# A change to a kernel

A Trainium2 kernel in Tile for eight cores. Each change is traced through the code before it is run; then its result is given, and at the end why.

## The inputs

From the reference program:

~~~python
kernel_name = 'mk_macaron_d1_jaxref_r8_d9d753'
~~~

The reference program's inputs, by name, type and shape, before any split over the cores:

~~~text
L0_attn_x: bfloat16 [32, 256, 128]
L0_attn_Wq: bfloat16 [128, 128]
L0_attn_Wk: bfloat16 [128, 128]
L0_attn_Wv: bfloat16 [128, 128]
L0_attn_Wo: bfloat16 [128, 128]
L0_attn_bo: bfloat16 [128]
L0_ffn_ln1_g: bfloat16 [128]
L0_ffn_ln1_b: bfloat16 [128]
L0_ffn_Wqkv: bfloat16 [128, 384]
L0_ffn_Wproj: bfloat16 [128, 128]
L0_ffn_ln2_g: bfloat16 [128]
L0_ffn_ln2_b: bfloat16 [128]
L0_ffn_Wgate: bfloat16 [128, 8]
L0_ffn_W1: bfloat16 [8, 128, 512]
L0_ffn_b1: bfloat16 [8, 512]
L0_ffn_W2: bfloat16 [8, 512, 128]
L0_ffn_b2: bfloat16 [8, 128]
~~~

## The kernel

This version passes the check below. Parts that the changes do not touch are left out, as marked.

~~~python
import math
import ml_dtypes
import numpy as np
import concourse.bass as bass
from concourse import mybir
from concourse.kernels.custom_comms.mesh import tile_mesh_allgather_device
dt = mybir.dt
AF = mybir.ActivationFunctionType
ALU = mybir.AluOpType
AX = mybir.AxisListType
F32, F16, BF16 = dt.float32, dt.float16, dt.bfloat16
GROUP = [list(range(8))]
EPS = 1e-5
CAPACITY = 2048.0
def input_shard_spec():
    return {}
def _f32_consts():
    p = np.arange(128)
    f = (p % 64) // 8 % 4
    inv = (1.0 / 10000.0 ** (np.arange(0, 8, 2, dtype=np.float32) / np.float32(8.0))).astype(np.float32)
    ang = np.arange(256, dtype=np.float32)[None, :] * inv[f][:, None]
    cos, sin = np.cos(ang), np.sin(ang)
    sc = np.float32(1.0 / math.sqrt(8.0))
    expw = np.tile(8.0 - np.arange(8, dtype=np.float32), (128, 1))
    return np.concatenate([cos * sc, sin * sc, cos, sin, expw], axis=1).astype(np.float32)
def _bf16_consts():
    p = np.arange(128)
    ident = np.eye(128)
    tri = (p[:, None] <= p[None, :]).astype(np.float64)
    ones = np.ones((128, 128))
    return np.concatenate([ident, tri, ones], axis=1).astype(ml_dtypes.bfloat16)
BIG = 60000.0
def _f16_consts():
    sel = np.zeros((128, 4, 2, 64))
    for hp in range(2):
        sel[48 + hp, :, hp, :] = 1.0
    r = np.arange(64)
    sel[64:, :, :] = BIG * np.eye(64)[:, None, None, :]
    tq = np.zeros((128, 64))
    tk = np.zeros((128, 64))
    tq[64:] = -BIG * (r[None, :] < r[:, None])
    tk[64:] = -BIG * (r[None, :] > r[:, None])
    return np.concatenate([sel.reshape(128, 512), tq, tk], axis=1).astype(np.float16)
# ... lines 44 to 46 left out
    def __init__(self, prio, gen, t, last):
        self.prio, self.gen, self.t, self.last, self.req = prio, gen, t, last, None
class Order:
    HOP, TABLE, BIAS = 0.2, 1.3, 0.15
    def __init__(self, tokens):
        self.free = {"pe": 0.0, "act": 0.0, "dve": 0.0, "pool": 0.0, "sp": 0.0}
        self.tokens = {k: [(0.0, f"{k}{i}") for i in range(n)] for k, n in tokens.items()}
        self.procs, self.cur, self.table = [], None, None
    def spawn(self, prio, gen):
        c = self.cur
        p = Proc(prio, gen, c.t if c else 0.0, c.last if c else None)
        self.procs.append(p)
        self.step(p, None)
    def step(self, p, value):
        keep, self.cur = self.cur, p
        try:
            p.req = p.gen.send(value)
        except StopIteration:
            self.procs.remove(p)
        self.cur = keep
    def delay(self, d):
        self.cur.t += d
    def fire(self, ev):
        ev.t = self.cur.t
    def put(self, token):
        self.tokens[token.rstrip("0123456789")].append((self.cur.t, token))
    def run(self):
        while self.procs:
            moved = True
            while moved:
                moved = False
                for p in list(self.procs):
                    if isinstance(p.req, Event) and p.req.t is not None:
                        p.t = max(p.t, p.req.t)
                        p.req = None
                        self.step(p, None)
                        moved = True
            best = None
            for p in self.procs:
                if p.req is None or isinstance(p.req, Event):
                    continue
                fastest = None
                for opt in p.req if isinstance(p.req, list) else (p.req,):
                    eng, d, tok, table = (opt + (None, None))[:4]
                    start = max(p.t + (0.0 if p.last == eng else self.HOP), self.free[eng])
                    if tok:
                        if not self.tokens[tok]:
                            continue
                        start = max(start, min(self.tokens[tok])[0] + self.HOP)
                    end = start + d + (self.BIAS if eng == "dve" else 0.0)
                    if fastest is None or end < fastest[0]:
                        fastest = (end, start, eng, d, tok, table)
                if fastest and (best is None or (fastest[1], p.prio) < best[0]):
                    best = ((fastest[1], p.prio), p) + fastest[2:]
            if best is None:
                assert not self.procs, [(p.prio, p.gen.__name__) for p in self.procs]
                return
            (start, _), p, eng, d, tok, table = best
            if table and table != self.table:
                self.table = table
                d += self.TABLE
            got = eng
            if tok:
                got = min(self.tokens[tok])
                self.tokens[tok].remove(got)
                got = got[1]
            p.t = self.free[eng] = start + d
            p.last = eng
            self.step(p, got)
def kernel(tc, ins, outs):
    nc = tc.nc
    V, S, G, T = nc.vector, nc.scalar, nc.gpsimd, nc.tensor
    out = outs[0]
    PS = bass.MemoryType.PSUM
    cf_d = nc.inline_tensor(_f32_consts(), name="cf32")
    cb_d = nc.inline_tensor(_bf16_consts(), name="cbf16")
    rk_d = nc.inline_tensor(
        np.repeat((np.arange(8)[None, :] < np.arange(8)[:, None]).astype(np.float32), 8, axis=1), name="rkmask"
    )
    ch_d = nc.inline_tensor(_f16_consts(), name="cf16")
    with (
        tc.manual_schedule(engines={mybir.EngineType.PE, mybir.EngineType.Activation, mybir.EngineType.DVE, mybir.EngineType.Pool}),
        tc.tile_pool(name="const", bufs=1) as cp,
        tc.tile_pool(name="state", bufs=1) as sp,
        tc.tile_pool(name="work", bufs=1) as wp,
        tc.tile_pool(name="small", bufs=3) as mp,
        tc.tile_pool(name="psum", bufs=1, space=PS) as psp,
    ):
        cb = cp.tile([128, 128 * 3], BF16, name="cb")
        nc.scalar.dma_start(out=cb[:], in_=cb_d[:, :])
        xin = [cp.tile([128, 4, 128], BF16, name=f"xin{j}") for j in range(2)]
        pid = nc.sync.partition_id()
        def load_x(j):
            xd = ins["L0_attn_x"][bass.ds(pid * 2 + 16 * j, 2), :, :].rearrange("b (q p) d -> p (b q) d", p=128)
            nc.sync.dma_start(out=xin[j][:], in_=xd)
        load_x(0)
        rows = cp.tile([36, 128], BF16, name="rows")
        for i, k in enumerate(["L0_ffn_ln1_g", "L0_ffn_ln1_b", "L0_ffn_ln2_g", "L0_ffn_ln2_b"]):
            nc.sync.dma_start(out=rows[32 + i : 33 + i, :], in_=ins[k][:].rearrange("(o d) -> o d", o=1))
        nc.sync.dma_start(out=rows[0:32, :], in_=ins["L0_ffn_b1"][:, :].rearrange("e (c f) -> (e c) f", f=128))
        wqkv = cp.tile([128, 384], BF16, name="wqkv")
        nc.scalar.dma_start(out=wqkv[:], in_=ins["L0_ffn_Wqkv"][:, :])
        ch = cp.tile([128, 640], F16, name="ch")
        nc.scalar.dma_start(out=ch[:], in_=ch_d[:, :])
        cf = cp.tile([128, 1024 + 8], F32, name="cf")
        nc.scalar.dma_start(out=cf[:], in_=cf_d[:, :])
        load_x(1)
        wproj = cp.tile([128, 128], BF16, name="wproj")
        nc.sync.dma_start(out=wproj[:], in_=ins["L0_ffn_Wproj"][:, :])
        wg = cp.tile([128, 8], BF16, name="wg")
        nc.sync.dma_start(out=wg[:], in_=ins["L0_ffn_Wgate"][:, :])
        bo = cp.tile([1, 128], BF16, name="bo")
        wa = cp.tile([128, 4, 128], BF16, name="wa")
        b2 = cp.tile([32, 4, 128], BF16, name="b2")
        rkm = cp.tile([128, 64], F32, name="rkm")
        w1 = cp.tile([128, 8, 512], BF16, name="w1")
        w2 = cp.tile([128, 8, 4, 128], BF16, name="w2")
        def load_rest():
            for e in range(0, 8, 2):
                yield ("sp", 1.0)
                nc.sync.dma_start(
                    out=w1[:, e : e + 2, :], in_=ins["L0_ffn_W1"][e : e + 2, :, :].rearrange("e d f -> d e f")
# ... lines 169 to 174 left out
            G.memset(b2[:], 0.0)
            yield ("sp", 3.0)
            for t in range(4):
                nc.sync.dma_start(out=b2[8 * t : 8 * t + 8, t, :], in_=ins["L0_ffn_b2"][:, :])
            nc.sync.dma_start(out=rkm[:], in_=rk_d[bass.ds(pid, 1), :].to_broadcast([128, 64]))
            yield ("sp", 2.5)
            for i, k in enumerate(["L0_attn_Wq", "L0_attn_Wk", "L0_attn_Wv", "L0_attn_Wo"]):
                nc.sync.dma_start(out=wa[:, i, :], in_=ins[k][:, :])
            nc.sync.dma_start(out=bo[:], in_=ins["L0_attn_bo"][:].rearrange("(o d) -> o d", o=1))
            O.delay(2.0)
            yield ("pool", 1.5)
            for j in range(2):
# ... lines 187 to 196 left out
        qd = [cp.tile([128, 2, 8, 256], F16, name=f"qd{j}") for j in range(3)]
        kz = [cp.tile([128, 8, 4, 2, 64], F16, name=f"kz{j}") for j in range(3)]
        kd = [cp.tile([128, 2, 8, 256], F16, name=f"kd{j}") for j in range(3)]
        qz = [cp.tile([128, 8, 4, 2, 64], F16, name=f"qz{j}") for j in range(3)]
        zsel = ch[:, 0:512].rearrange("p (o c) -> p o c", o=1).to_broadcast([128, 8, 512])
        def clear_copy(d):
            G.memset(d[:, 1, :, :].rearrange("p a t -> p (a t)").bitcast(F32), 0.0)
        def set_mask(eng, d, c0):
            m = ch[:, c0 : c0 + 64].rearrange("p (o c) -> p o c", o=1).to_broadcast([128, 32, 64])
            eng(d[:, 0, :, :].rearrange("p a (b t) -> p (a b) t", t=64), m)
        def set_select(eng, d):
            eng(d[:].rearrange("p a b h t -> p (a b h t)").rearrange("p (u c) -> p u c", c=512), zsel)
        nhalf = cp.tile([128, 8], F32, name="nhalf")
        V.memset(nhalf[:], -0.5)
        euler = cp.tile([128, 32], F32, name="euler")
        V.memset(euler[:], math.e)
        for d in (kd[0], kd[1]):
            clear_copy(d)
        id16 = cp.tile([128, 128], F16, name="id16")
        V.tensor_copy(id16[:], idb)
        id32 = cp.tile([128, 128], F32, name="id32")
        V.tensor_copy(id32[:], idb)
        scr = [nc.dram_tensor(f"scr{i}", [2, 2, 3, 8, 8, 256], F16) for i in range(12)]
        mscr = [nc.dram_tensor(f"mscr{i}", [2, 8, 4, 64], F16) for i in range(12)]
        vz = [cp.tile([128, 2, 4, 8, 18], F16, name=f"vz{j}") for j in range(2)]
        prob = [cp.tile([128, 6 * 512], F16, name=f"prob{i}") for i in range(2)]
        cols = cp.tile([128, 36], F32, name="cols")
        b1c = cols[:, 0:32].rearrange("p (e c) -> p e c", e=8)
        g1c, be1c, g2c, be2c = (cols[:, 32 + i : 33 + i] for i in range(4))
        perm = lambda a: a.rearrange("p (h i c) -> p h i c", h=2, i=8)
        wqr = cp.tile([128, 4, 128], BF16, name="wqr")
        wvf = cp.tile([128, 128], BF16, name="wvf")
        wap = cp.tile([128, 2, 128], BF16, name="wap")
        wv5 = wqkv[:].rearrange("p (c h s i) -> p s h i c", h=2, s=3, i=8)
        O = Order({"m": 2, "st": 3, "mx": 2, "po": 1, "front": 2, "ln": 2, "wv": 2})
        table = lambda n: [Event() for _ in range(n)]
        ready_m, ready_s, ready_v, ready_w = table(3), table(3), Event(), Event()
        fed, sent_hi, sent, loaded, filled, max_done, maxed, score_done = (table(12) for _ in range(8))
        valued = table(12)
        def bank(tok, shape, dtype=F32):
            return psp.tile(shape, dtype, tag=tok, name=tok)
        def prepare():
            O.delay(3.5)
            yield ("dve", 0.6)
            set_mask(V.tensor_copy, kd[0], 576)
            O.delay(2.0)
            tok = yield ("pe", 0.2, "m")
            prow = bank(tok, [128, 36], BF16)
            T.transpose(prow[:], rows[:], idb[0:36, 0:36])
            yield ("dve", 0.1)
            V.tensor_copy(cols[:], prow[:])
            prow = None
            O.put(tok)
            for j in (1, 0):
                yield ("dve", 0.9)
                r = perm(wqr[:, 2 * j + 1, :])
                for hp in range(2):
                    V.tensor_copy(perm(wqr[:, 2 * j, :])[:, hp, :, :], wv5[:, j, hp, :, :])
                    V.tensor_scalar(
# ... lines 256 to 281 left out
            set_mask(V.tensor_copy, qd[0], 512)
            yield ("act", 3.5)
            set_select(S.copy, kz[0])
            O.fire(ready_s[0])
            yield ("pool", 2.4)
            clear_copy(qd[1])
            clear_copy(kd[2])
            yield ("dve", 0.6)
            set_mask(V.tensor_copy, qd[1], 512)
            yield ("act", 3.5)
            set_select(S.copy, kz[1])
            O.fire(ready_s[1])
            yield ("pool", 4.0)
            set_mask(G.tensor_copy, kd[2], 576)
            yield ("act", 3.5)
            set_select(S.copy, qz[2])
            O.fire(ready_m[2])
            yield ("pool", 6.0)
            clear_copy(qd[2])
            set_mask(G.tensor_copy, qd[2], 512)
            for t_ in prob:
                G.memset(t_[:, 2048:3072].bitcast(F32), 0.0)
            yield ("act", 3.5)
            set_select(S.copy, kz[2])
            O.fire(ready_s[2])
        x = [sp.tile([128, 4, 128], F32, name=f"x{j}") for j in range(2)]
        xn = [sp.tile([128, 4, 128], F32, name=f"xn{j}") for j in range(2)]
        h2 = [sp.tile([128, 512], F16, name=f"h2_{j}") for j in range(2)]
        h2lo = [sp.tile([128, 512], F16, name=f"h2lo_{j}") for j in range(2)]
        saved = sp.tile([128, 8, 4, 128], F16, name="saved")
        def stats(src, double, k):
            yield ("dve", 0.4)
            st = wp.tile([128, 2, 6], F32, tag="bst" + k, name="bst")
            mv = wp.tile([128, 2, 2], F32, tag="mv" + k, name="mv")
            ve = wp.tile([128, 2, 2], F32, tag="ve" + k, name="ve")
            r = wp.tile([128, 2, 2], F32, tag="r" + k, name="r")
            for t in range(2):
                V.bn_stats(st[:, t, :], src[:, t, :])
            O.delay(0.1)
            yield ("dve", 0.15)
            for t in range(2):
                V.bn_aggr(mv[:, t, :], st[:, t, :])
            O.delay(0.1)
            yield ("dve", 0.15)
            V.tensor_scalar(out=ve[:, 0, :], in0=mv[:, :, 1], scalar1=EPS, scalar2=None, op0=ALU.add)
            if double:
                V.tensor_scalar(
                    out=ve[:, 1, :], in0=mv[:, :, 1], scalar1=1.0 + EPS, scalar2=EPS * EPS, op0=ALU.mult, op1=ALU.add
                )
            n = 2 if double else 1
            yield ("pool", 0.98 if double else 0.66)
            G.tensor_tensor(
                out=r[:, 0:n, :], in0=ve[:, 0:n, :], in1=nhalf[:, 0 : 2 * n].rearrange("p (a t) -> p a t", t=2), op=ALU.pow
            )
            return mv, r, ve[:, 1, :]
        def normalize(dst, src, mv, r, vec, k):
            yield ("dve", 0.1)
            nm = wp.tile([128, 2], F32, tag="nmr" + k, name="nmr")
            V.scalar_tensor_tensor(out=nm[:], in0=mv[:, :, 0], scalar=-1.0, in1=r, op0=ALU.mult, op1=ALU.mult)
            vec = (yield [("act", 0.78), ("dve", 0.6)]) == "dve"
            for t in range(2):
                if vec:
# ... lines 344 to 349 left out
        def turned(src, d32, gcol, bcol, vec):
            tok = yield ("pe", 0.3, "m")
            p = bank(tok, [128, 256])
            for t in range(2):
                T.transpose(p[:, 128 * t : 128 * t + 128], src[:, t, :], id32[:])
            vec = (yield [("act", 0.47), ("dve", 0.45)]) == "dve"
            if vec:
                if gcol is not None:
                    V.tensor_scalar(out=d32[:], in0=p[:], scalar1=gcol, scalar2=bcol, op0=ALU.mult, op1=ALU.add)
                else:
                    V.tensor_copy(d32[:], p[:])
            elif gcol is not None:
                S.activation(d32[:], p[:], AF.Identity, bias=bcol, scale=gcol)
            else:
                S.copy(d32[:], p[:])
            p = None
            O.put(tok)
        copy_on = {"dve": V.tensor_copy, "act": S.copy, "pool": G.tensor_copy}
        def split(hi, lo, d32, vec):
            copy_on[(yield [("dve", 0.2), ("act", 0.28)])](hi, d32[:])
            (V if (yield [("dve", 0.35), ("pool", 0.65)]) == "dve" else G).tensor_tensor(out=lo, in0=d32[:], in1=hi, op=ALU.subtract)
        SC = 1.0 / math.sqrt(8.0)
        GATHER = 8.0
        flat = lambda a: a.rearrange("p (o f) -> p o f", o=1)
        def front(A, b, vec):
# ... lines 375 to 378 left out
            src = A["src"][j][:, 2 * bb : 2 * bb + 2, :]
            k = yield ("dve", 0.0, "front")
            W = lambda shape, dtype, tag: wp.tile(shape, dtype, tag=tag + k, name=tag)
            mv, r, w_ = yield from stats(src, rope, k)
            xh = xn[j][:, 2 * bb : 2 * bb + 2, :] if rope else W([128, 2, 128], F32, "xh")
            yield from normalize(xh, src, mv, r[:, 1 if rope else 0, :], vec, k)
            if rope:
                A["scale"][b] = mp.tile([128, 2], F32, tag=f"scale{b}", name="scale")
# ... lines 387 to 391 left out
            yield from turned(xh, d32, g1c if rope else None, be1c, vec)
            h16, hlo = W([128, 256], F16, "h16"), W([128, 256], F16, "hlo")
            yield from split(h16[:], hlo[:], d32, vec)
            hl = W([128, 2, 3, 256], F16, "hl")
            sd = scr[idx]
            def send(w, a, b_):
                for hp in range(2):
                    yield ("sp", 0.5)
                    nc.sync.dma_start(
                        out=sd[w, hp, a:b_, :, :, :].rearrange("s i c t -> (i c) s t"),
                        in_=hl[64 * hp : 64 * hp + 64, w, a:b_, :],
                    )
            def lower(w, hi32, f):
                lo = hl[:, w, 1 if w else 2, :]
                if f is not None:
                    yield ("dve", 0.34)
                    V.scalar_tensor_tensor(out=lo, in0=hi32[0][:, w, :], scalar=f, in1=hl[:, w, 0, :], op0=ALU.mult, op1=ALU.subtract)
                else:
                    e_ = V if (yield [("dve", 0.35), ("pool", 0.65)]) == "dve" else G
                    e_.tensor_tensor(out=lo, in0=hi32, in1=hl[:, w, 0, :], op=ALU.subtract)
                copy_on[(yield [("dve", 0.13), ("pool", 0.35), ("act", 0.28)])](hl[:, w, 2 if w else 1, :], hl[:, w, 0, :])
# ... lines 413 to 437 left out
            else:
# ... lines 439 to 444 left out
                for w in (1, 0):
                    f = 1.0 if w else SC
                    if (yield [("dve", 0.33), ("act", 0.28)]) == "dve":
                        V.tensor_scalar(out=hl[:, w, 0, :], in0=p[:, w, :], scalar1=f, scalar2=None, op0=ALU.mult)
                    else:
# ... lines 450 to 452 left out
                def rest(tok):
                    for w in (1, 0):
                        yield from lower(w, held, 1.0 if w else SC)
                        if w == 0:
                            held.clear()
                            O.put(tok)
                        yield gate[w]
                        yield from send(w, 1, 3)
                        O.fire(gate[2 + w])
                O.spawn(O.cur.prio, rest(tok))
                for w in (1, 0):
                    yield from send(w, 0, 1)
# ... lines 465 to 468 left out
            if idx < 4:
                yield ready_v
            tok = yield ("pe", 0.15, "m")
            pv = bank(tok, [128, 2, 128])
            for t in range(2):
# ... lines 474 to 476 left out
            for hp in range(2):
                for kp in range(2):
                    copy_on[(yield [("dve", 0.2), ("act", 0.16)])](
                        vz[j][64 * hp : 64 * hp + 64, bb, kp::2, :, 9 * hp : 9 * hp + 8],
                        pv[64 * kp : 64 * kp + 64, :, :].rearrange("p k (c h i) -> p k c h i", h=2, i=8)[:, :, :, hp, :],
                    )
            pv = None
            O.put(tok)
            O.fire(valued[idx])
            for w in (1, 0):
                yield gate[2 + w]
            O.fire(sent[idx])
            O.put(k)
        def loads(idx):
            yield sent_hi[idx]
# ... lines 492 to 494 left out
            yield ready_m[n]
            O.delay(1.6)
            for hp in range(2):
                yield ("sp", 0.4)
                nc.sync.dma_start(
                    out=kd[n][8 * hp : 8 * hp + 8, :, :, :].rearrange("p c a t -> p c (a t)"),
                    in_=flat(sd[1, hp, 0, :, :, :].rearrange("i c t -> i (c t)")).to_broadcast([8, 2, 2048]),
                )
                yield ("sp", 0.55)
                nc.sync.dma_start(
                    out=qz[n][8 * hp : 8 * hp + 8, :, :, hp, :],
                    in_=sd[0, hp, 0, :, :, :].rearrange("i c (b t) -> i c b t", b=4),
                )
            O.delay(2.0)
            O.fire(loaded[idx])
        def loads_s(idx):
            yield sent[idx]
            yield loaded[idx]
            if idx >= 3:
                yield score_done[idx - 3]
            n, sd = idx % 3, scr[idx]
            yield ready_s[n]
            O.delay(1.6)
            yield ("sp", 0.4)
            nc.sync.dma_start(
                out=qd[n][0:48, :, :, :].rearrange("p c a t -> p c (a t)"),
                in_=flat(sd[0, :, :, :, :, :].rearrange("h s i c t -> (h s i) (c t)")).to_broadcast([48, 2, 2048]),
            )
            for hp in range(2):
                yield ("sp", 0.55)
                nc.sync.dma_start(
                    out=kz[n][24 * hp : 24 * hp + 24, :, :, hp, :],
                    in_=sd[1, hp, :, :, :, :].rearrange("s i c (b t) -> (s i) c b t", b=4),
                )
            O.delay(2.2)
            O.fire(filled[idx])
        def maxima():
            for idx in range(12):
                yield loaded[idx]
                raw = mp.tile([128, 2, 5, 8], F32, tag="raw", name="raw")
                box = []
                for n in range(10):
                    tok = yield ("pe", 0.27, "mx")
                    O.cur.prio = 10 * idx
                    O.spawn(10 * idx, reduce_bank(tok, idx, n, max_bank(tok, idx, n), raw, box))
                O.fire(max_done[idx])
        def max_bank(tok, idx, n):
            m_ = idx % 3
            gg, p = divmod(n, 5)
            mx = bank(tok, [128, 512])
            jobs = [(p, 3, 0), (p, 2, 256), (p, 0, 448)] if p < 4 else [(c, 1, 128 * c) for c in range(4)]
            for x_, (c, i, o) in enumerate(jobs):
                c += 4 * gg
                lw = qz[m_][:, c, i, :, :].rearrange("p h t -> p (h t)")
                if i:
                    T.matmul(
                        mx[:, o : o + 64 * i], lw, kd[m_][:, 1, c, 0 : 64 * i], start=x_ == 0, stop=False
                    )
                t0 = 64 * i
                T.matmul(
                    mx[:, o + 64 * i : o + 64 * i + 64], lw, kd[m_][:, 0, c, t0 : t0 + 64],
                    start=False, stop=x_ == len(jobs) - 1,
                )
            return mx
        def reduce_bank(tok, idx, n, mx, raw, box):
            gg, p = divmod(n, 5)
            yield ("dve", 0.6)
            V.tensor_reduce(
                out=raw[:, gg, p, :], in_=mx[:].rearrange("p (s k) -> p s k", k=64), axis=AX.X, op=ALU.max, negate=True
            )
            mx = None
            O.put(tok)
            box.append(n)
            if len(box) < 10:
                return
            O.delay(0.1)
            yield ("dve", 0.4)
            nm = mp.tile([128, 2, 4, 4], F16, tag="nm", name="nm")
            V.tensor_copy(nm[:, :, :, 0], raw[:, :, 0:4, 7])
            V.tensor_reduce(out=nm[:, :, :, 3], in_=raw[:, :, 0:4, 0:4], axis=AX.X, op=ALU.min)
            V.tensor_reduce(out=nm[:, :, :, 2], in_=raw[:, :, 0:4, 4:7], axis=AX.X, op=ALU.min)
            V.tensor_reduce(
                out=nm[:, :, :, 1], in_=raw[:, :, 4, :].rearrange("p g (c s) -> p g c s", s=2), axis=AX.X, op=ALU.min
            )
            ms = mscr[idx]
            tok = yield ("pe", 0.1, "m")
            pn = bank(tok, [32, 128], F16)
            T.transpose(pn[:], nm[:].rearrange("p g c i -> p (g c i)"), id16[:])
            e_ = yield [("act", 0.16), ("dve", 0.13)]
            nmT = wp.tile([32, 128], F16, tag=f"nmT{idx % 6}", name="nmT")
            copy_on[e_](nmT[:], pn[:])
            pn = None
            O.put(tok)
            if idx >= 3:
                yield score_done[idx - 3]
            yield ready_s[idx % 3]
            yield ("pool", 0.55)
            G.dma_start(
                out=ms[:, :, :, :].rearrange("h c i q -> (c i) h q"), in_=nmT[:].rearrange("p (h q) -> p h q", h=2)
            )
            O.delay(1.7)
            yield ("pool", 0.55)
            G.dma_start(
                out=qd[idx % 3][48:50, :, :, :].rearrange("p c a t -> p c (a t)"),
                in_=flat(ms[:, :, :, :].rearrange("h c i q -> h (c i q)")).to_broadcast([2, 2, 2048]),
            )
            O.delay(2.6)
            O.fire(maxed[idx])
        def score_bank(tok, idx, gg, p):
            m_ = idx % 3
            st = bank(tok, [128, 512])
            if p < 4:
                jobs = [(p, 0, 0, 1, 0), (p, 0, 1, 3, 64), (p, 1, 2, 2, 256), (p, 2, 2, 1, 384), (p, 2, 3, 1, 448)]
            else:
                jobs = [(c, kb, kb, 1, 128 * c + 32 * (kb - 1)) for c in range(4) for kb in (1, 3)]
            for x_, (c, kb, qb, n, o) in enumerate(jobs):
                c += 4 * gg
                t0 = 64 * qb
                T.matmul(
                    st[:, o : o + 64 * n], kz[m_][:, c, kb, :, :].rearrange("p h t -> p (h t)"),
                    qd[m_][:, 0 if kb == qb else 1, c, t0 : t0 + 64 * n], start=x_ == 0, stop=x_ == len(jobs) - 1,
                )
            return st
        def exp_bank(tok, st, p, pr, box, done):
            yield ("act", 0.48, None, "exp")
            if p < 4:
                S.activation(pr[:, 512 * p : 512 * p + 512], st[:], AF.Exp)
            else:
                zp = pr[:, 2048:3072].rearrange("p (s z q) -> p s z q", z=2, q=64)
                S.activation(zp[:, :, 1, :], st[:].rearrange("p (s q) -> p s q", q=64), AF.Exp)
            st = None
            O.put(tok)
            box.append(p)
            if len(box) == 5:
                O.fire(done)
        def pv_pair(b, gg, p, pr, po):
            j, bb = divmod(b, 2)
            c = 4 * gg + p
            o, z = 512 * p, 2048 + 256 * p
            first = c == 0
            for qt, kb, o_ in (
                (0, 0, o), (0, 1, z), (1, 0, o + 128), (1, 1, o + 256), (1, 2, o + 384), (1, 3, z + 128),
            ):
                T.matmul(
                    po[:, qt, c, :], pr[:, o_ : o_ + 128], vz[j][:, bb, kb, c, :], start=first, stop=c == 7 and kb == 3,
                )
                first = False
        used = [[Event(), Event()]]
        def scores(A):
            expd = [[Event(), Event()] for _ in range(4)]
            weighed = table(8)
            O.spawn(O.cur.prio, weigh(A, expd, weighed))
            before = A["before"]
            if before is not None:
                yield before
            for b in range(4):
# ... lines 651 to 684 left out
        def weigh_end(A, b, tok, po):
# ... lines 686 to 688 left out
            rl = wp.tile([128, 2, 16, 1], F32, tag="rl" + k, name="rl")
# ... lines 690 to 692 left out
            on = wp.tile([128, 2, 16, 8], F16, tag="on" + k, name="on")
# ... lines 694 to 701 left out
            oT = wp.tile([128, 256], F16, tag="oT" + k, name="oT")
# ... lines 703 to 717 left out
        def tl(tag, dtype=F32):
            return mp.tile([128, 4, 8], dtype, tag=tag, name=tag)
        bc = lambda a: a.rearrange("p (t o) -> p t o", o=1).to_broadcast([128, 4, 8])
        ew = expw.rearrange("p (o e) -> p o e", o=1).to_broadcast([128, 4, 8])
        def onehot(src, mxv, tag):
# ... lines 723 to 730 left out
            wm = mp.tile([128, 4], F32, tag=tag + "m", name=tag + "m")
# ... lines 732 to 738 left out
        def route(j, box, tok, mkb, ge, exp_ok):
# ... lines 740 to 746 left out
            mx1 = mp.tile([128, 4], F32, tag="mx1", name="mx1")
# ... lines 748 to 754 left out
            def power():
                if exp_ok():
                    yield ("act", 0.12)
                    S.activation(ee[:], ex[:], AF.Exp)
                else:
                    yield ("pool", 5.5)
                    G.tensor_tensor(out=ee[:], in0=euler[:].rearrange("p (t e) -> p t e", t=4), in1=ex[:], op=ALU.pow)
                O.fire(powered)
# ... lines 763 to 769 left out
            mx2 = mp.tile([128, 4], F32, tag="mx2", name="mx2")
# ... lines 771 to 774 left out
            mkb[j] = mp.tile([128, 4, 8], BF16, tag=f"mkb{j}", name="mkb")
            V.tensor_tensor(out=mkb[j][:], in0=oh1[:], in1=oh2[:], op=ALU.add)
            def gates():
                yield powered
                yield ("dve", 0.1)
                sm = mp.tile([128, 4], F32, tag="sm", name="sm")
# ... lines 781 to 783 left out
                rs_ = mp.tile([128, 4], F32, tag="rs_", name="rs_")
# ... lines 785 to 787 left out
                g_ = mp.tile([128, 4, 8], F32, tag=f"ge{j}", name="ge")
# ... lines 789 to 796 left out
        def ffn(ly, finish, src):
            A = {
# ... lines 799 to 802 left out
            turned_ = table(4)
            def emit(b, box, tok):
                j, bb = divmod(b, 2)
                xs = xn[j][:, 2 * bb : 2 * bb + 2, :]
# ... lines 807 to 813 left out
                box.clear()
                O.put(tok)
                O.spawn(O.cur.prio, after(b, j, bb, xs, cs))
            def after(b, j, bb, xs, cs):
                vec = b == 3
                k = yield ("dve", 0.0, "ln")
                mv, r, _ = yield from stats(xs, False, k)
                xh = wp.tile([128, 2, 128], F32, tag="xh" + k, name="xh")
                yield from normalize(xh, xs, mv, r[:, 0, :], vec, k)
                d32 = wp.tile([128, 256], F32, tag="d32" + k, name="d32")
                yield from turned(xh, d32, g2c, be2c, vec)
                yield from split(h2[j][:, cs], h2lo[j][:, cs], d32, vec)
                O.put(k)
                O.fire(turned_[b])
                if bb == 0:
                    return
                yield turned_[b - 1]
                tok = yield ("pe", 0.15, "m")
                pg = bank(tok, [128, 4, 8])
                for t in range(4):
                    ts_ = slice(128 * t, 128 * t + 128)
                    T.matmul(pg[:, t, :], h2[j][:, ts_], wg[:], start=t == 0, stop=False)
                for t in range(4):
                    ts_ = slice(128 * t, 128 * t + 128)
                    T.matmul(pg[:, t, :], h2lo[j][:, ts_], wg[:], start=False, stop=t == 3)
                O.spawn(O.cur.prio, settle(j))
                box, pg = [pg], None
                yield from route(j, box, tok, mkb, ge, lambda: not A["gelu"])
                O.fire(masked[j])
            A["emit"], masked = emit, table(2)
            def settle(j):
                yield masked[j]
                tok = yield ("pe", 0.1, "m")
                tot = bank(tok, [128, 8])
                for t in range(4):
                    T.matmul(tot[:], oneb, mkb[j][:, t, :], start=t == 0, stop=t == 3)
                yield ("dve", 0.1)
                mine = mp.tile([128, 8], F32, tag="mine", name="mine")
                V.tensor_copy(mine[:], tot[:])
                tot = None
                O.put(tok)
                every = mp.tile([128, 8, 8], F32, tag=f"every{j}", name="every")
                tile_mesh_allgather_device(tc, every[:], mine[:], "R p f -> S p R f", replica_groups=GROUP)
                t_gather = O.cur.t + GATHER
                tok = yield ("pe", 0.1, "m")
                pc = bank(tok, [128, 4, 8])
                T.matmul(pc[:], trib, mkb[j][:], start=True, stop=False)
                for d in range(1, 4):
                    T.matmul(pc[:, d:4, :], oneb, mkb[j][:, 0 : 4 - d, :], start=False, stop=d == 3)
                yield ("dve", 0.1)
                cn = mp.tile([128, 4, 8], F32, tag=f"cn{j}", name="cn")
                V.tensor_copy(cn[:], pc[:])
                pc = None
                O.put(tok)
                O.cur.t = max(O.cur.t, t_gather)
                yield ge["done"][j]
                if j == 0:
                    yield ("dve", 0.25)
                    A["room"] = mp.tile([128, 8], F32, tag="room", name="room")
                    V.tensor_reduce(out=A["room"][:], in_=every[:].rearrange("p r e -> p e r"), axis=AX.X, op=ALU.add)
                    V.tensor_scalar(
                        out=A["room"][:], in0=A["room"][:], scalar1=-1.0, scalar2=CAPACITY, op0=ALU.mult, op1=ALU.add
                    )
                yield ("dve", 0.14)
                wev = mp.tile([128, 8, 8], F32, tag="wev", name="wev")
                V.tensor_tensor(out=wev[:], in0=every[:], in1=rkm[:].rearrange("p (r e) -> p r e", r=8), op=ALU.mult)
                O.delay(0.12)
                yield ("dve", 0.14)
                off = mp.tile([128, 8], F32, tag="off", name="off")
                V.tensor_reduce(out=off[:], in_=wev[:].rearrange("p r e -> p e r"), axis=AX.X, op=ALU.add)
                O.delay(0.12)
                yield ("dve", 0.08)
                lim = mp.tile([128, 1, 8], F32, tag="lim", name="lim")
                if j == 0:
                    V.tensor_scalar(out=lim[:, 0, :], in0=off[:], scalar1=-1.0, scalar2=CAPACITY, op0=ALU.mult, op1=ALU.add)
                else:
                    V.tensor_tensor(out=lim[:, 0, :], in0=A["room"][:], in1=off[:], op=ALU.subtract)
                O.delay(0.12)
                yield ("dve", 0.1)
                keep = tl("keep")
                V.tensor_tensor(out=keep[:], in0=cn[:], in1=lim[:].to_broadcast([128, 4, 8]), op=ALU.is_le)
                O.delay(0.12)
                yield ("dve", 0.1)
                gk = mp.tile([128, 4, 8], F32, tag=f"gk{j}", name="gk")
                V.tensor_tensor(out=gk[:], in0=ge[j][:], in1=keep[:], op=ALU.mult)
                kept[j] = gk
                aside, A["aside"][j] = A["aside"][j], []
                def put_in():
                    for e in aside:
                        yield ("dve", 1.05)
                        combine(j, e, saved[:, e, :, :])
                    O.fire(A["emptied"][j])
                O.spawn(O.cur.prio + 1, put_in())
                tok = yield ("pe", 0.13, "m")
                pgt = bank(tok, [32, 128])
                T.transpose(pgt[:], gk[:].rearrange("p t e -> p (t e)"), id32[:])
                yield ("dve", 0.2)
                geT = mp.tile([32, 128], F16, tag=f"geT{j}", name="geT")
                V.tensor_copy(geT[:], pgt[:])
                pgt = None
                O.put(tok)
                tok = yield ("pe", 0.3, "m")
                pb2 = bank(tok, [128, 4, 128])
                T.matmul(pb2[:], geT[:], b2[:], start=True, stop=True)
                yield ("dve", 0.6)
                V.tensor_tensor(out=xn[j][:], in0=xn[j][:], in1=pb2[:], op=ALU.add)
                pb2 = None
                O.put(tok)
                one_less(j)
            def combine(j, e, y):
                for t in range(4):
                    V.scalar_tensor_tensor(
                        out=xn[j][:, t, :], in0=y[:, t, :], scalar=kept[j][:, t, e : e + 1], in1=xn[j][:, t, :],
                        op0=ALU.mult, op1=ALU.add,
                    )
                one_less(j)
            left = [9, 9]
            def one_less(j):
                left[j] -= 1
                if left[j] == 0:
                    finish(j)
            A["aside"], A["emptied"], A["gelu"] = [[], []], table(2), False
            def moe():
                units = [(j, e) for j in range(2) for e in range(8)]
                gelued, read = table(16), table(16)
                def prio(j):
                    return 40 * ly + 35 + 50 * j
                def second():
                    for i, (j, e) in enumerate(units):
                        O.cur.prio = prio(j)
                        yield gelued[i]
                        hm = prob[i % 2][:, 0:2048].rearrange("p (c t) -> p c t", c=4)
                        if j:
                            yield A["emptied"][0]
                        tok = None
                        for c in range(4):
                            if tok is None:
                                tok = yield ("pe", 0.27, "mx")
                                pe = bank(tok, [128, 4, 128])
                            else:
                                yield ("pe", 0.27)
                            for f in range(4):
                                T.matmul(
                                    pe[:, c, :], hm[:, f, 128 * c : 128 * c + 128], w2[:, e, f, :],
                                    start=c == 0 and f == 0, stop=c == 3 and f == 3,
                                )
                        O.fire(read[i])
                        O.spawn(prio(j), gather(j, e, pe, tok))
                        pe = None
                    O.fire(A["done"])
                def gather(j, e, pe, tok):
                    yield ("dve", 1.05 if j in kept else 0.6)
                    if j in kept:
                        combine(j, e, pe)
                    else:
                        V.tensor_copy(saved[:, e, :, :], pe[:])
                        A["aside"][j].append(e)
                    pe = None
                    O.put(tok)
                def gelu(tok, ph, hm, c, e, i, box):
                    yield ("act", 0.59, None, "gelu")
                    S.activation(hm[:, c, :], ph[:], AF.Gelu, bias=b1c[:, e, c : c + 1])
                    ph = None
                    O.put(tok)
                    box.append(c)
                    if len(box) == 4:
                        O.fire(gelued[i])
                yield A["scored"]
                A["gelu"] = True
                O.spawn(prio(0), second())
                for i, (j, e) in enumerate(units):
                    O.cur.prio = prio(j)
                    yield A["weighed"][6 + i] if i < 2 else read[i - 2]
                    yield turned_[2 * j]
                    yield turned_[2 * j + 1]
                    hm = prob[i % 2][:, 0:2048].rearrange("p (c t) -> p c t", c=4)
                    box = []
                    for c in range(4):
                        tok = yield ("pe", 0.27, "st")
                        ph = bank(tok, [128, 512])
                        T.matmul(ph[:], w1[:, e, 128 * c : 128 * c + 128], h2[j][:], start=True, stop=True)
                        O.spawn(prio(j), gelu(tok, ph, hm, c, e, i, box))
                        ph = None
            A["moe"] = moe
            return A
        def finish_first(j):
            V.scalar_tensor_tensor(out=x[j][:], in0=xn[j][:], scalar=0.5, in1=xin[j][:], op0=ALU.mult, op1=ALU.add)
            for bb in range(2):
                O.fire(fed[4 + 2 * j + bb])
        def emit_mid(b, box, tok):
            j, bb = divmod(b, 2)
            xs = x[j][:, 2 * bb : 2 * bb + 2, :]
            yield ("dve", 0.34)
            V.tensor_tensor(out=xs, in0=xs, in1=box[0][:], op=ALU.add)
            box.clear()
            O.put(tok)
            O.fire(fed[8 + b])
        od = out[:, :, :].rearrange("(j b) (q p) d -> p j (b q) d", j=2, p=128)
        def finish_last(j):
            xo = sp.tile([128, 512], BF16, name=f"xo{j}")
# ... lines 1014 to 1018 left out
            tile_mesh_allgather_device(tc, gat, xo[:], "R p f -> S p R f", replica_groups=GROUP)
            for n, q in enumerate((nc.sync, nc.gpsimd, nc.sync, nc.gpsimd)):
                q.dma_start(
                    out=od[:, j, 8 * n : 8 * n + 8, :],
                    in_=gat[:, 2 * n : 2 * n + 2, :].rearrange("p r (t d) -> p (r t) d", t=4),
                )
        def seq(A):
            yield from scores(A)
# ... lines 1027 to 1032 left out
        for b in range(4):
            fed[b].t = 6.5
        O.spawn(5, prepare())
        O.spawn(90, load_rest())
        for A in (A1, A2, A3):
            for b in range(4):
                idx = 4 * A["ly"] + b
                O.spawn(10 * idx + 3, front(A, b, idx < 2 or 4 <= idx < 8))
                O.spawn(10 * idx, loads(idx))
                O.spawn(10 * idx + 1, loads_s(idx))
        O.spawn(0, maxima())
        for A in (A1, A2, A3):
            O.spawn(1, seq(A))
        for A in (A1, A3):
            O.spawn(35, A["moe"]())
        O.run()
~~~

## The check

Each version is built for the chip and then run in the instruction-level simulator with its race detector on. The run must end, and the outputs must be finite and agree with the reference within bounds. A version can fail by a data race, a semaphore race, a deadlock, NaN or inf, wrong values, a read of memory that it has not written, or a refusal by the build. The simulator fills memory that was never written with NaN and refuses most reads of bytes that still belong to an earlier tile. Tile gives a tile its slot at its first write; tiles of one tag take their slots in the order in which the code first writes them, while other ready work may be reordered; a deadlock over slots is found when the kernel is built. The race detector takes semaphore waits and drains, with what follows from them, as order. Queue order serves between TensorE's matmuls and transposes, except in the row-tile case below; on another engine it does not order a compute instruction's write after an earlier compute instruction's read, whatever the distance. It also counts as data races, when nothing orders them, two engines on one PSUM bank and 32-partition quadrant, reads included; two matmuls from different row tiles of one tiling mode into one bank and quadrant; and two Pool instructions in which different Q7 cores both read or both write the same 16 partitions, the cores being counted from each operand's start partition. A wait on an engine's compute instruction covers its earlier compute instructions. Most reads of SBUF or PSUM bytes last written under another tensor's name are refused, padding included.

## Change 1, to the kernel above

~~~diff
--- before.py
+++ after.py
@@ -129,7 +129,7 @@
         tc.tile_pool(name="const", bufs=1) as cp,
         tc.tile_pool(name="state", bufs=1) as sp,
         tc.tile_pool(name="work", bufs=1) as wp,
-        tc.tile_pool(name="small", bufs=3) as mp,
+        tc.tile_pool(name="small", bufs=2) as mp,
         tc.tile_pool(name="psum", bufs=1, space=PS) as psp,
     ):
         cb = cp.tile([128, 128 * 3], BF16, name="cb")
@@ -308,7 +308,7 @@
         xn = [sp.tile([128, 4, 128], F32, name=f"xn{j}") for j in range(2)]
         h2 = [sp.tile([128, 512], F16, name=f"h2_{j}") for j in range(2)]
         h2lo = [sp.tile([128, 512], F16, name=f"h2lo_{j}") for j in range(2)]
-        saved = sp.tile([128, 8, 4, 128], F16, name="saved")
+        saved = sp.tile([128, 4, 4, 128], F16, name="saved")
         def stats(src, double, k):
             yield ("dve", 0.4)
             st = wp.tile([128, 2, 6], F32, tag="bst" + k, name="bst")
@@ -528,15 +528,17 @@
                 )
             O.delay(2.2)
             O.fire(filled[idx])
+        VIA_ACT = (0, 1, 4, 5, 6, 7, 8, 9)
         def maxima():
             for idx in range(12):
                 yield loaded[idx]
                 raw = mp.tile([128, 2, 5, 8], F32, tag="raw", name="raw")
+                copied = wp.tile([128, 5, 512], F16, tag="copied", name="copied") if idx in VIA_ACT else None
                 box = []
-                for n in range(10):
+                for n in (0, 5, 1, 6, 2, 7, 3, 8, 4, 9):
                     tok = yield ("pe", 0.27, "mx")
                     O.cur.prio = 10 * idx
-                    O.spawn(10 * idx, reduce_bank(tok, idx, n, max_bank(tok, idx, n), raw, box))
+                    O.spawn(10 * idx, reduce_bank(tok, idx, n, max_bank(tok, idx, n), raw, copied, box))
                 O.fire(max_done[idx])
         def max_bank(tok, idx, n):
             m_ = idx % 3
@@ -556,16 +558,32 @@
                     start=False, stop=x_ == len(jobs) - 1,
                 )
             return mx
-        def reduce_bank(tok, idx, n, mx, raw, box):
+        def reduce_bank(tok, idx, n, mx, raw, copied, box):
             gg, p = divmod(n, 5)
-            yield ("dve", 0.6)
-            V.tensor_reduce(
-                out=raw[:, gg, p, :], in_=mx[:].rearrange("p (s k) -> p s k", k=64), axis=AX.X, op=ALU.max, negate=True
-            )
+            if copied is not None and gg == 0:
+                yield ("act", 0.48)
+                S.copy(copied[:, p, :], mx[:])
+            else:
+                yield ("dve", 0.6)
+                V.tensor_reduce(
+                    out=raw[:, gg, p, :], in_=mx[:].rearrange("p (s k) -> p s k", k=64), axis=AX.X, op=ALU.max, negate=True
+                )
             mx = None
             O.put(tok)
             box.append(n)
-            if len(box) < 10:
+            if copied is not None and p == 4 and gg == 0:
+                c = copied[:].rearrange("p b (s k) -> p (b s) k", k=64)
+                for k, d in ((32, 0.75), (16, 0.4), (8, 0.25)):
+                    O.delay(0.1)
+                    yield ("dve", d)
+                    V.tensor_tensor(out=c[:, :, 0:k], in0=c[:, :, 0:k], in1=c[:, :, k : 2 * k], op=ALU.max)
+                O.delay(0.1)
+                yield ("dve", 0.4)
+                V.tensor_reduce(
+                    out=raw[:, 0, :, :].rearrange("p b s -> p (b s)"), in_=c[:, :, 0:8], axis=AX.X, op=ALU.max, negate=True
+                )
+                box.append("tree")
+            if len(box) < (10 if copied is None else 11):
                 return
             O.delay(0.1)
             yield ("dve", 0.4)
@@ -899,9 +917,9 @@
                 kept[j] = gk
                 aside, A["aside"][j] = A["aside"][j], []
                 def put_in():
-                    for e in aside:
+                    for s_, e in enumerate(aside):
                         yield ("dve", 1.05)
-                        combine(j, e, saved[:, e, :, :])
+                        combine(j, e, saved[:, s_, :, :])
                     O.fire(A["emptied"][j])
                 O.spawn(O.cur.prio + 1, put_in())
                 tok = yield ("pe", 0.13, "m")
@@ -966,7 +984,7 @@
                     if j in kept:
                         combine(j, e, pe)
                     else:
-                        V.tensor_copy(saved[:, e, :, :], pe[:])
+                        V.tensor_copy(saved[:, len(A["aside"][j]), :, :], pe[:])
                         A["aside"][j].append(e)
                     pe = None
                     O.put(tok)
~~~

### Trace

1. The diff, hunk by hunk.
 - Pool `small` goes from `bufs=3` to `bufs=2`, for every `mp` tag: `raw`, `nm`, `scale{b}`, `mkb{j}`, `ge{j}`, `every{j}` and others.
 - `saved` shrinks from 8 to 4 expert slots.
 - `maxima` gains `VIA_ACT`, a `wp` tile `copied` [128,5,512] F16 (tag `copied`, one slot), and the bank order 0,5,1,6,2,7,3,8,4,9.
 - `reduce_bank`: gg 0 banks are copied by ScalarE into `copied`; a DVE tree of three `tensor_tensor` max and one `tensor_reduce` fills `raw[:, 0]`. The join count becomes 11.
 - `put_in` and `gather` index `saved` by position in `aside` instead of by `e`.

2. `saved` slots. `V.tensor_copy(saved[:, len(A["aside"][j]), :, :], pe[:])` is followed by the append with no yield between, so slots run 0, 1, 2, 3. `put_in` enumerates the same list, so slot s_ pairs with its expert. Both j start at slot 0. `if j: yield A["emptied"][0]` makes every j=1 matmul in `second` follow the emission of the j=0 reads, and Tile orders the WAR. A fifth aside entry would be out of bounds. That count depends on `kept` timing and on parts of `route` left out, so it stays unproven.

3. Space. `saved` loses 4·4·128·2... in bytes per partition, 4 slots × 512 × 2 = 4096. `copied` adds 5·512·2 = 5120. The smaller `small` pool gives back one slot of every tag, with two `every` tags alone returning 512 bytes. The `small` slots given back outweigh the 5120 − 4096 = 1024 bytes added, so no full sum is needed.

4. Legality. ScalarE reads one PSUM bank and writes SBUF F16, which is allowed. The tree works SBUF to SBUF with both inputs at partition 0: `c` is [128,40,64], steps 32, 16 and 8 write `0:k` from `0:k` and `k:2k`, and the last reduce gives [128,40] into `raw[:,0]` of 5·8 = 40. The output coincides exactly with in0, element by element, and in1 is disjoint. Shapes agree.

5. Are all five copies emitted before the tree? The tree belongs to n=4 (p 4, gg 0). Copies n=0,1,2,3 have equal priority, earlier times and earlier places in `procs`, and selection is by strict `<`. So ScalarE gets p 0 to 4 in order, and n=4's own copy is last. The tree reads only written bytes.

6. Join. Ten appends plus "tree" make 11, and exactly one process sees 11, whether n=9 or the tree ends last. For idx 2, 3, 10 and 11 the count is 10. This closes.

7. Values. Diagonal blocks carry -BIG·BIG = -3.6e9 in PSUM, beyond F16, so `copied` can hold -inf there if the conversion overflows; the Trainium skill does not say whether it saturates. Each row of a diagonal block keeps its own key, so the maximum is finite, and max never forms NaN. Since `nm` was F16 already and rounding is monotonic, the final maxima are the same. A residue remains only if an infinite intermediate is itself refused.

8. `raw` with two slots. The first write of raw idx+2 comes after ten banks of idx+1, while the reads of raw idx come soon after its tree and at lower priority number. That seems comfortable.

9. `copied` with one slot: can copies of idx+1 be placed ahead of something the tree of idx needs? `Order` has no token for `copied`, so it books the idx+1 copy on ScalarE without waiting for the tree. The real Act instruction, though, must wait until the last access of the old tile, the `tensor_reduce` over `c[:, :, 0:8]`. With `manual_schedule`, PE, Act and DVE keep emission order.

10. Hand run of `Order` for idx 4 then 5 with both loaded (4 and 5 are fed together by `finish_first(0)`), DVE and Act otherwise free, two `mx` tokens a and b.
 - n=0: PE 0–0.27, Act 0.47–0.95, frees a. n=5: PE 0.27–0.54, DVE 0.74–1.34, frees b.
 - The Act chain repeats every 1.15 and the DVE chain every 1.27. n=4: PE 4.60–4.87, Act 5.07–5.55. n=9: PE 5.35–5.62, DVE 5.82–6.42.
 - Tree step 1 could start at 5.55+0.1+0.2 = 5.85, so it runs 6.42–7.17.
 - idx 5, n=0' takes a: PE 5.75–6.02, Act copy 6.22–6.70. In reality this copy waits for the end of the tree.
 - n=5' takes b: PE 6.62–6.89, DVE ready 7.09. Tree step 2 carries `O.delay(0.1)`, start 7.27, so n=5' goes first, 7.17–7.77. Its bank came from DVE n=9, so this alone is harmless.
 - n=1' takes a: PE 6.90. Bank a is still held by copy n=0', so this matmul waits for that Act copy.
 - Tree step 2 runs 7.77–8.17. n=6' takes b: PE 7.97–8.24, behind n=1' on PE; DVE ready 8.44.
 - Tree step 3 runs 8.27–8.52. The final reduce may start at 8.62, but n=6' may start at 8.52. The smaller start wins before priority is looked at, so n=6' is emitted first.

11. Does that order close a cycle? DVE reduce n=6' waits for PE matmul n=6'. That stands behind PE matmul n=1', which waits for the release of bank a by Act copy n=0'. That copy waits for the single `copied` slot, released by the final tree reduce of idx 4. That reduce stands behind DVE reduce n=6'. The cycle is closed: DVE, PE, Act, DVE.

12. Could other work hide it? Front, score and exp instructions shift the times, and parts of `front`, `loads` and `scores` are left out. Still, every tree step has the 0.1 delay that lets any ready DVE request in, and the transitions 0→1 and 4→5 through 8→9 each offer a chance; one suffices. Only a gap between the loads at every transition would avoid it.

13. Weighing. Values, join, shapes and `saved` indexing hold on the printed lines. The infinite F16 intermediate and the unseen aside count are lesser risks. The first expected failure is the slot cycle on `copied`, found while the kernel is built. The forecast is a deadlock, with doubt about the hidden timing.

Verdict before the run: it deadlocks (chance of passing: 30 in 100).

### Result

The version produced NaN or inf.

~~~text
concourse.bass_interp.WorkerFailure: Worker process crashed during simulation: 1 (exit code 1), 2 (exit code 1), 3 (exit code 1), 4 (exit code 1), 5 (exit code 1), 6 (exit code 1), 7 (exit code 1), 8 (exit code 1)
Worker 1 raised bass_rust.NonfiniteError: copied_337 has 15872 nonfinite elements, 9.6875%
(The other workers' errors are in this exception's `raised`, and on stderr.)
~~~

## Trying a fix

Step 7 found it: -3.6e9 becomes -inf in F16 `copied` (copied_337). Two heads, 16 diagonal blocks and 32·31/2 pairs give 15872, which is 9.6875% of the first tree step's 128·40·32 elements. The mask product must fit F16; shrinking `BIG` leaves unmasked maxima exact.

~~~diff
--- before.py
+++ after.py
@@ -30,5 +30,5 @@
     ones = np.ones((128, 128))
     return np.concatenate([ident, tri, ones], axis=1).astype(ml_dtypes.bfloat16)
-BIG = 60000.0
+BIG = 200.0
 def _f16_consts():
     sel = np.zeros((128, 4, 2, 64))
~~~

Masked entries become about -40000, finite in F16 with room for scores of thousands, while Exp of them is still zero. Unmasked products do not change, and neither do the order, the sizes or the tile slots. The simulation had started, so the build passed without the forecast slot deadlock or an index beyond `saved`. A left-out use of `BIG`, or a later race that the stop hid, remains possible. Chance of passing: 85 in 100.

The patched version passed the check.

The run confirms that masked scores of -40000 pass as finite F16 and that the check's comparison with the reference holds; the patched version was not run on a chip. The patch cures the fault, keeps all of the change and adds no order. It gives up mask margin, also in the score banks. "The mask product must fit F16" is too strong: a BF16 `copied` holds -3.6e9. `Order` still lacks a token for `copied`.

## Why change 1 failed

The rule that decides the case, no inf even on the way, comes from the check and the message: a max that later discards the -inf does not excuse it. Before the change `V.tensor_reduce` took the masked scores straight from F32 PSUM into F32 `raw`, and only maxima, each row with its own key, reached F16 in `nm`. The objection shown is the checker's; the version was not run on a chip.

The trace in hindsight. Step 7 met the cause, then closed on finite final maxima and left an infinite intermediate as a "residue", although the check lists NaN or inf as a failure of its own. Step 13 ranked it a lesser risk. The F16 dtype against BIG·BIG, with masked keys in every diagonal block, brought the value out of range on every schedule; the slot cycle was only possible.

Step 10 assumed DVE and Act free of front, score and exp work, and the cycle of step 11 rests on its order. The sums hold under that premise, but the premise was never shown. Step 12's "Only a gap between the loads at every transition would avoid it" was too strong: other work that holds DVE past both starts makes them tie in `Order`, and then `p.prio` puts the tree of the earlier idx first. The build gave a program that reached simulation, so the cycle did not form in the failing version. The patched version passed without a token for `copied`, so the bookkeeping gap named in step 9 is still there and formed no cycle in this schedule either.

To carry over. When a change copies PSUM scores that include mask products into a narrower dtype, compare the largest product with that dtype's range. Under this check an intermediate -inf fails even if a later max would discard it.
